# Causal masking of the fourth head pair moved from the Vector engine to a bias matmul plus a Scalar-engine Relu, with the score matmuls regrouped per half

A Trainium2 kernel in raw Bass, reviewed for correctness before it was run.

## The reference

~~~python
import numpy as np
import jax
import jax.numpy as jnp
def _softmax(x, axis=-1):
    return jax.nn.softmax(x, axis=axis)
def _gelu(x):
    return jax.nn.gelu(x, approximate=True)
def _silu(x):
    return jax.nn.silu(x)
def _sigmoid(x):
    return jax.nn.sigmoid(x)
def _layernorm(x, axis=-1, eps=1e-05):
    m = jnp.mean(x, axis=axis, keepdims=True)
    v = jnp.var(x, axis=axis, keepdims=True)
    return (x - m) / jnp.sqrt(v + eps)
def _scatter_add(tgt, idx, src, axis=0):
    return tgt.at[idx].add(src)
def _segment_sum(src, seg, n):
    return jax.ops.segment_sum(src, seg, n)
kernel_name = 'mk_metaformer_d1_conv_nchw512_r4_27f5c6'
def setup_inputs(seed: int=0):
    np.random.seed(seed)
    _w = jnp.asarray
    def _rec_inputs():
        import jax
        import jax.numpy as jnp
        _gk = jax.random.key(seed)
        x = 1.648e-05 + 1 * jax.random.normal(jax.random.fold_in(_gk, 1), (8, 128, 48, 48), jnp.float32)
        return x
    x = _rec_inputs()
    def _L0_conv_setup():
        import jax, jax.numpy as jnp
        import numpy as np
        HEADS = 8
        EMBED = 128
        def _feature(t):
            return jax.nn.elu(t) + 1.0
        def _to_multihead(t, heads):
            n, c, h, w = t.shape
            t = t.reshape(n, heads, c // heads, h * w)
            return jnp.transpose(t, (0, 1, 3, 2))
        def _linear_causal_numerator(Q, K, V):
            n, heads, L, dk = Q.shape
            dv = V.shape[-1]
            Qs = jnp.moveaxis(Q, 2, 0)
            Ks = jnp.moveaxis(K, 2, 0)
            Vs = jnp.moveaxis(V, 2, 0)
            S0 = jnp.zeros((n, heads, dk, dv), Q.dtype)
            def step(S, qkv):
                q, k, v = qkv
                S = S + k[..., :, None] * v[..., None, :]
                o = jnp.einsum('nhk,nhkv->nhv', q, S)
                return (S, o)
            _, outs = jax.lax.scan(step, S0, (Qs, Ks, Vs))
            return jnp.moveaxis(outs, 0, 2)
        key = jax.random.key(seed)
        k0, k1, k2 = jax.random.split(key, 3)
        x = jax.random.normal(k0, (8, 128, 48, 48), dtype=jnp.float32)
        scale = 1.0 / np.sqrt(512.0)
        Wq = jax.random.normal(k1, (128, 128), dtype=jnp.float32) * scale
        bq = jnp.zeros((128,), dtype=jnp.float32)
        Wkv = jax.random.normal(k2, (256, 128), dtype=jnp.float32) * scale
        bkv = jnp.zeros((256,), dtype=jnp.float32)
        return {'x': x, 'Wq': Wq, 'bq': bq, 'Wkv': Wkv, 'bkv': bkv}
    _L0_conv_all = _L0_conv_setup()
    _L0_conv_in = {k: v for k, v in _L0_conv_all.items() if k in ('Wq', 'bq', 'Wkv', 'bkv')}
    del _L0_conv_all
    def _L0_ffn_setup():
        import jax, jax.numpy as jnp
        import numpy as np
        B, C, IN_LEN, OUT_LEN, E, TOP_K, N_I = (1, 2048, 128, 128, 8, 2, 16)
        key = jax.random.key(seed)
        ks = jax.random.split(key, 8)
        w = lambda k, shape, sc=0.02: jax.random.normal(k, shape, dtype=jnp.float32) * sc
        return {'x': jax.random.normal(ks[0], (B, C, IN_LEN), dtype=jnp.float32), 'Ins_tk': jax.random.normal(ks[1], (B, N_I, OUT_LEN), dtype=jnp.float32), 'gate_w': w(ks[2], (IN_LEN, E)), 'expert_w': w(ks[3], (E, IN_LEN, OUT_LEN)), 'expert_b': jnp.zeros((E, OUT_LEN), dtype=jnp.float32), 'gamma_w': w(ks[4], (E, OUT_LEN)), 'beta_w': w(ks[5], (E, OUT_LEN, OUT_LEN)), 'rmod_w': w(ks[6], (OUT_LEN, E))}
    _L0_ffn_all = _L0_ffn_setup()
    _L0_ffn_in = {k: v for k, v in _L0_ffn_all.items() if k in ('Ins_tk', 'gate_w', 'expert_w', 'expert_b', 'gamma_w', 'beta_w', 'rmod_w')}
    del _L0_ffn_all
    return {'x': x, 'L0_conv_Wq': _L0_conv_in['Wq'], 'L0_conv_bq': _L0_conv_in['bq'], 'L0_conv_Wkv': _L0_conv_in['Wkv'], 'L0_conv_bkv': _L0_conv_in['bkv'], 'L0_ffn_Ins_tk': _L0_ffn_in['Ins_tk'], 'L0_ffn_gate_w': _L0_ffn_in['gate_w'], 'L0_ffn_expert_w': _L0_ffn_in['expert_w'], 'L0_ffn_expert_b': _L0_ffn_in['expert_b'], 'L0_ffn_gamma_w': _L0_ffn_in['gamma_w'], 'L0_ffn_beta_w': _L0_ffn_in['beta_w'], 'L0_ffn_rmod_w': _L0_ffn_in['rmod_w']}
def reference(x, L0_conv_Wq, L0_conv_bq, L0_conv_Wkv, L0_conv_bkv, L0_ffn_Ins_tk, L0_ffn_gate_w, L0_ffn_expert_w, L0_ffn_expert_b, L0_ffn_gamma_w, L0_ffn_beta_w, L0_ffn_rmod_w):
    import jax
    import jax.numpy as jnp
    def _L0_conv_ref(x, Wq, bq, Wkv, bkv):
        import jax, jax.numpy as jnp
        import numpy as np
        HEADS = 8
        EMBED = 128
        def _feature(t):
            return jax.nn.elu(t) + 1.0
        def _to_multihead(t, heads):
            n, c, h, w = t.shape
            t = t.reshape(n, heads, c // heads, h * w)
            return jnp.transpose(t, (0, 1, 3, 2))
        def _linear_causal_numerator(Q, K, V):
            n, heads, L, dk = Q.shape
            dv = V.shape[-1]
            Qs = jnp.moveaxis(Q, 2, 0)
            Ks = jnp.moveaxis(K, 2, 0)
            Vs = jnp.moveaxis(V, 2, 0)
            S0 = jnp.zeros((n, heads, dk, dv), Q.dtype)
            def step(S, qkv):
                q, k, v = qkv
                S = S + k[..., :, None] * v[..., None, :]
                o = jnp.einsum('nhk,nhkv->nhv', q, S)
                return (S, o)
            _, outs = jax.lax.scan(step, S0, (Qs, Ks, Vs))
            return jnp.moveaxis(outs, 0, 2)
        n, _, h, w = x.shape
        q = jnp.einsum('nchw,oc->nohw', x, Wq) + bq[None, :, None, None]
        kv = jnp.einsum('nchw,oc->nohw', x, Wkv) + bkv[None, :, None, None]
        K_, V_ = (kv[:, :EMBED], kv[:, EMBED:])
        Q = _feature(_to_multihead(q, HEADS))
        K = _feature(_to_multihead(K_, HEADS))
        V = _to_multihead(V_, HEADS)
        den = 1.0 / (jnp.einsum('nhld,nhld->nhl', Q, jnp.cumsum(K, axis=1)) + 1e-10)
        num = _linear_causal_numerator(Q, K, V)
        out = num * den[..., None]
        out = jnp.transpose(out, (0, 1, 3, 2)).reshape(n, -1, h, w)
        return out
    def _L0_ffn_ref(x, Ins_tk, gate_w, expert_w, expert_b, gamma_w, beta_w, rmod_w):
        import jax, jax.numpy as jnp
        import numpy as np
        B, C, IN_LEN, OUT_LEN, E, TOP_K, N_I = (1, 2048, 128, 128, 8, 2, 16)
        Bx, Cx, L = x.shape
        xf = x.reshape(-1, L)
        ins = Ins_tk[0]
        router_gamma = jnp.mean(ins @ rmod_w, axis=0)
        logits = xf @ gate_w + router_gamma
        probs = jax.nn.softmax(logits.astype(jnp.float32), axis=-1)
        rw, sel = jax.lax.top_k(probs, TOP_K)
        combine = jnp.sum(jax.nn.one_hot(sel, E, dtype=rw.dtype) * rw[..., None], axis=1)
        gam = jnp.mean(ins @ gamma_w.T, axis=0)
        bet = jnp.einsum('nh,ehd->ed', ins, beta_w) / N_I
        eo = jnp.einsum('nl,eld->end', xf, expert_w) + expert_b[:, None, :]
        mod = gam[:, None, None] * eo + bet[:, None, :]
        out = jnp.einsum('ne,end->nd', combine, mod)
        return out.reshape(Bx, Cx, OUT_LEN)
    def _gn(v, G=32, eps=1e-05):
        B_, C_, H_, W_ = v.shape
        g = v.reshape(B_, G, C_ // G, H_, W_)
        m = jnp.mean(g, axis=(2, 3, 4), keepdims=True)
        s = jnp.var(g, axis=(2, 3, 4), keepdims=True)
        return ((g - m) / jnp.sqrt(s + eps)).reshape(v.shape)
    def _ln_c(v, eps=1e-06):
        m = jnp.mean(v, axis=1, keepdims=True)
        s = jnp.var(v, axis=1, keepdims=True)
        return (v - m) / jnp.sqrt(s + eps)
    def _ln_t(v, eps=1e-05):
        m = jnp.mean(v, axis=-1, keepdims=True)
        s = jnp.var(v, axis=-1, keepdims=True)
        return (v - m) / jnp.sqrt(s + eps)
    def _to_tokens(v):
        B_, C_, H_, W_ = v.shape
        return v.reshape(B_, C_, H_ * W_).transpose(0, 2, 1)
    def _from_tokens(t, like):
        B_, C_, H_, W_ = like.shape
        return t.transpose(0, 2, 1).reshape(B_, C_, H_, W_)
    x = x + _L0_conv_ref(_ln_c(x), L0_conv_Wq, L0_conv_bq, L0_conv_Wkv, L0_conv_bkv)
    t = _to_tokens(x)
    t = t + _L0_ffn_ref(_ln_t(t), L0_ffn_Ins_tk, L0_ffn_gate_w, L0_ffn_expert_w, L0_ffn_expert_b, L0_ffn_gamma_w, L0_ffn_beta_w, L0_ffn_rmod_w)
    x = _from_tokens(t, x)
    return x
_drawn_inputs = setup_inputs
def setup_inputs(seed=0):
    import zlib
    import numpy as np
    out = dict(_drawn_inputs(seed))
    spreads = {'L0_conv_bq': (0.0, 0.8), 'L0_conv_bkv': (0.0, 0.1), 'L0_ffn_expert_b': (0.0, 2.0)}
    factors = {'L0_ffn_Ins_tk': 8.0,
     'L0_ffn_gate_w': 8.0,
     'L0_ffn_expert_w': 8.0,
     'L0_ffn_gamma_w': 8.0,
     'L0_ffn_beta_w': 8.0,
     'L0_ffn_rmod_w': 8.0}
    for name, (base, spread) in spreads.items():
        noise = np.random.default_rng([zlib.crc32(name.encode()), seed]).standard_normal(out[name].shape)
        drawn = base * np.exp(spread * noise) if base else spread * noise
        out[name] = jnp.asarray(drawn.astype(out[name].dtype))
    for name, factor in factors.items():
        out[name] = (out[name] * factor).astype(out[name].dtype)
    return out
~~~

## The kernel before

This version passed the check below.

Parts that the change does not touch are left out, as marked.

~~~python
from contextlib import ExitStack
import concourse.bass as bass
from concourse import mybir
F32 = mybir.dt.float32
F32R = mybir.dt.float32r
ALU = mybir.AluOpType
ACT = mybir.ActivationFunctionType
AX = mybir.AxisListType.X
IMAGES, CH, TOKENS = 8, 128, 48 * 48
HEADS, HD = 8, 16
EXPERTS, INSTR = 8, 16
T = 128
U = 4
CHUNKS = TOKENS // T
PAR = IMAGES // U
GROUPS = PAR * CHUNKS
PAIRS = HEADS // 2
WIDE = T + EXPERTS
IN_N = 3
QUAD = 32
HALF_U = U // 2
BIG = 1.0e30
FIRST_WEIGHTS, REST_WEIGHTS = 5, 7
CONSTS = 3 + EXPERTS + 8
FIRST_DVE = 3 + 1 + 4
REST_DVE = 2 + 6 + EXPERTS + 2 + 4
POOL_A = HEADS - 1
POOL_C = 1
POOL_Y = 2 * U
DVE_A = 2
ROUTE = ("logits", "maximum", "ranks", "first rank", "largest", "others", "maximum of others", "sum of exp",
         "equal to it", "its reciprocal", "ranks of others", "softmax", "second rank", "scaled softmax",
         "second largest", "both")
DVE_C = 1 + len(ROUTE)
DVE_Y = 2 * U
class Group:
    def __init__(self, half, par):
        self.half, self.par, self.i = half, par, half * PAR + par
def program(nc, x_d, wq_d, bq_d, wkv_d, bkv_d, ins_d, gate_d, ew_d, eb_d, gamma_d, beta_d, rmod_d, out_d):
    ctx = ExitStack()
    with ctx:
        def sb(name, shape, dtype=F32):
            return ctx.enter_context(nc.sbuf_tensor(name, shape, dtype))
        def ps(name):
            return ctx.enter_context(nc.psum_tensor(name, [128, 512], F32))
        def sem(name):
            return ctx.enter_context(nc.semaphore(name))
        ident = sb("ident", [128, 128])
        tri = sb("tri", [128, T])
        heads_mask = sb("heads_mask", [128, 128])
        parity = sb("parity", [128, 2])
        order = sb("order", [128, U, EXPERTS])
        centre = sb("centre", [128, 128])
        mean_ins = sb("mean_ins", [INSTR, 128])
        minus_half = sb("minus_half", [128, U])
        w_raw = sb("w_raw", [128, 3, 128])
        w_t = sb("w_t", [128, 384])
        w_qkv = sb("w_qkv", [128, 384])
        w_high = sb("w_high", [128, 384], F32R)
        w_low = sb("w_low", [128, 384], F32R)
        b_qkv = sb("b_qkv", [128, 384])
        gate_raw = sb("gate_raw", [128, EXPERTS])
# ... lines 63 to 130 left out
        y = sb("y", [128, PAR, U, 128])
        coef3 = sb("coef3", [128, PAR, U, 3 * QUAD], F32R)
        coef_t = sb("coef_t", [3 * QUAD, PAR, U * T], F32R)
        o = sb("o", [128, PAR, U, T])
        big = [ps(f"big{n}") for n in range(4)]
        bank_t = ps("bank_t")
        bank_p = ps("bank_p")
        bank_q = ps("bank_q")
        bank_n = ps("bank_n")
        names = ("consts setup first_loaded rest_loaded first_pe first_dve rest_pe rest_dve "
                 "xt_done x_high_done x_low_done x_res_done stats1_done rstd1_done proj_done qkv_done ex_done "
                 "feat_done k_first_done v_pad_done qk_done den_done qn_done kt_done k_evac qt_done q_evac "
                 "score_done prob_done kv_done kv_evac state_done inter_done pv_done x1_done "
                 "x1t_done high_done low_done lg_raw_done stats2_done rstd2_done lg_read lgm_done pexp_done "
                 "coef_done coef_high_done coef_low_done scale_done "
                 "y_done y_one_done y_act_done y_dve_done y_sum_done ct_done ct_evac out_done o_done "
                 "dve_s dve_a dve_c dve_y pool_s pool_a pool_c pool_y").split()
        S = {n: sem(n) for n in names}
        x_loaded = [sem(f"x_loaded{b}") for b in range(PAR)]
        stored = [sem(f"stored{b}") for b in range(PAR)]
        def dram(d, g):
            return d[U * g.par:U * g.par + U, :, bass.ds(g.half * T, T)].rearrange("n p t -> p n t")
        def need(eng, name, count):
            if not isinstance(count, int) or count > 0:
                eng.wait_ge(S[name], count)
        def is_first(g):
            return g is not None and isinstance(g.i, int) and g.i == 0
        def steps(eng, step):
            def grp(n):
                return Group(n // PAR, n % PAR) if 0 <= n < GROUPS else None
            first, last = 2, CHUNKS - 2
            for k in range(-2, PAR * first):
# ... lines 163 to 170 left out
        def _(sp):
            def load(g):
                need(sp, "xt_done", g.i - PAR + 1)
                need(sp, "x_low_done", g.i - PAR + 1)
                need(sp, "x_res_done", g.i - PAR + 1)
                sp.dma_start(x[:, g.par], dram(x_d, g)).then_inc(x_loaded[g.par], 16)
# ... lines 177 to 186 left out
            for n, (dst, src) in enumerate(weights):
                sp.dma_start(dst, src).then_inc(S["first_loaded" if n < FIRST_WEIGHTS else "rest_loaded"], 16)
            load(Group(0, 1))
            def step(s, a, b, c, d):
# ... lines 191 to 193 left out
                if a:
                    ahead = Group(a.half + 1, a.par)
                    if not isinstance(ahead.i, int) or ahead.i < GROUPS:
                        load(ahead)
            steps(sp, step)
            for b in range(PAR):
                sp.wait_ge(stored[b], 16 * CHUNKS)
        @block.gpsimd
        def _(pool):
            nc.gpsimd.memset(ident[:], 0.0).then_inc(S["setup"], 1)
            nc.gpsimd.memset(tri[:], 1.0).then_inc(S["setup"], 1)
            nc.gpsimd.memset(heads_mask[:], 1.0).then_inc(S["setup"], 1)
            pool.wait_ge(S["setup"], 3)
            nc.gpsimd.affine_select(out=ident[:], in_=ident[:], compare_op=ALU.not_equal, fill=1.0, base=0,
                                    pattern=[[-1, 128]], channel_multiplier=1).then_inc(S["consts"], 1)
            nc.gpsimd.affine_select(out=tri[:], in_=tri[:], compare_op=ALU.is_ge, fill=0.0, base=0,
                                    pattern=[[1, T]], channel_multiplier=-1).then_inc(S["consts"], 1)
            blocks = heads_mask[:].rearrange("p (h d) -> p h d", d=HD)
            nc.gpsimd.affine_select(out=blocks, in_=blocks, compare_op=ALU.is_ge, fill=0.0, base=0,
                                    pattern=[[-HD, HEADS], [0, HD]], channel_multiplier=1).then_inc(S["setup"], 1)
            pool.wait_ge(S["setup"], 4)
            nc.gpsimd.affine_select(out=blocks, in_=blocks, compare_op=ALU.is_ge, fill=0.0, base=HD - 1,
                                    pattern=[[HD, HEADS], [0, HD]], channel_multiplier=-1).then_inc(S["consts"], 1)
            for e in range(EXPERTS):
                nc.gpsimd.memset(order[:, :, e:e + 1], float(EXPERTS - e)).then_inc(S["consts"], 1)
            nc.gpsimd.memset(mean_ins[:], 1.0 / INSTR).then_inc(S["consts"], 1)
            nc.gpsimd.memset(minus_half[:], -0.5).then_inc(S["consts"], 1)
            nc.gpsimd.memset(eps[:, 0], 1e-6).then_inc(S["consts"], 1)
            nc.gpsimd.memset(eps[:, 1], 1e-5).then_inc(S["consts"], 1)
            nc.gpsimd.memset(v_pad[:], 0.0).then_inc(S["consts"], 1)
            nc.gpsimd.memset(state[:], 0.0).then_inc(S["consts"], 1)
            nc.gpsimd.memset(coef3[:].bitcast(F32), 0.0).then_inc(S["consts"], 1)
            nc.gpsimd.memset(e_bias3[:].bitcast(F32), 0.0).then_inc(S["consts"], 1)
            pool.wait_ge(S["consts"], CONSTS)
            def deviation(done, n, mv, ve, eps_, out, inner, count):
                need(pool, done, n + 1)
                nc.gpsimd.tensor_tensor(ve[:], mv[:, :, 1], eps_, ALU.add).then_inc(S[inner], 1)
                need(pool, inner, count)
                return nc.gpsimd.tensor_tensor(out, ve[:], minus_half[:], ALU.pow)
            def step(s, a, b, c, d):
                if c:
                    p, n = c.par, c.i
                    need(pool, "scale_done", n - 1)
                    deviation("stats2_done", n, mv2[:, p], ve2, eps[:, 1], rstd2[:, p], "pool_c", POOL_C * n + 1)\
                        .then_inc(S["rstd2_done"], 1)
                if d:
                    sum_experts(d, 3)
                if c:
                    p, n = c.par, c.i
                    need(pool, "high_done", n + 1)
                    need(pool, "y_done", 8 * (n - 1))
                    nc.gpsimd.tensor_tensor(x1_low[:, p], x1[:, p], x1_high[:, p].bitcast(F32), ALU.subtract)\
                        .then_inc(S["low_done"], 1)
                if a:
                    p, n = a.par, a.i
                    f = feat[:, p].rearrange("p u (s h d) -> p u s h d", s=2, d=HD)
                    need(pool, "feat_done", 2 * (n + 1))
                    nc.gpsimd.tensor_tensor(k_sum[:, :, 1], f[:, :, 1, 0], f[:, :, 1, 1], ALU.add)\
                        .then_inc(S["pool_a"], 1)
                    for h in range(2, HEADS):
                        need(pool, "pool_a", POOL_A * n + h - 1)
                        nc.gpsimd.tensor_tensor(k_sum[:, :, h], k_sum[:, :, h - 1], f[:, :, 1, h], ALU.add)\
                            .then_inc(S["pool_a"], 1)
                    need(pool, "pool_a", POOL_A * (n + 1))
# ... lines 258 to 266 left out
                if s:
                    need(pool, "x_high_done", s.i + 1)
                    need(pool, "proj_done", U * (s.i - 1))
                    nc.gpsimd.tensor_tensor(x_low[:, s.par], x[:, s.par], x_high[:, s.par].bitcast(F32),
                                            ALU.subtract).then_inc(S["x_low_done"], 1)
                if a:
                    need(pool, "den_done", n + 1)
# ... lines 274 to 285 left out
                if b:
                    need(pool, "kv_evac", b.i + 1)
                    need(pool, "inter_done", b.i + 1)
                    mine = state[:, U * b.par:U * b.par + U]
                    nc.gpsimd.tensor_tensor(mine, mine, kv_new[:], ALU.add).then_inc(S["state_done"], 1)
                if c:
                    sum_experts(c, 2)
            def sum_experts(c, u):
                n, s = c.i, u % 2
                need(pool, "y_act_done", U * n + u + 1)
                if u == 0:
                    need(pool, "out_done", n - 1)
                nc.gpsimd.tensor_tensor(y_act[:, s, 0:2], y_act[:, s, 0:2], y_act[:, s, 2:4], ALU.add)\
                    .then_inc(S["pool_y"], 1)
                need(pool, "pool_y", POOL_Y * n + 2 * u + 1)
                nc.gpsimd.tensor_tensor(y_sum[:, s], y_act[:, s, 0], y_act[:, s, 1], ALU.add)\
                    .then_inc(S["pool_y"], 1)
                need(pool, "pool_y", POOL_Y * n + 2 * u + 2)
                need(pool, "y_dve_done", U * n + u + 1)
                nc.gpsimd.tensor_tensor(y[:, c.par, u], y_sum[:, s], y_dve[:, s], ALU.add)\
                    .then_inc(S["y_sum_done"], 1)
            steps(pool, step)
        @block.scalar
        def _(act):
            def exponentials(a, h):
                need(act, "qkv_done", U * a.i + HALF_U * (h + 1))
                need(act, "feat_done", 2 * (a.i - 1) + h + 1)
                nc.scalar.activation(ex[:, 2 * h:2 * h + 2], qkv[:, a.par, 2 * h:2 * h + 2, 0:256], ACT.Exp,
                                     bias=-1.0).then_inc(S["ex_done"], 1)
            def expert_products(c, u):
                n, s = c.i, u % 2
                need(act, "y_done", 2 * (U * n + u) + 2)
                need(act, "y_dve_done", U * n + u - 1)
                nc.scalar.activation(y_one[:, s], big[2 * s + 1][:, 0:128], ACT.Copy,
                                     scale=scale[:, c.par, u, 4:5]).then_inc(S["y_one_done"], 1)
                need(act, "y_sum_done", U * n + u - 1)
                for e in range(4):
                    last = nc.scalar.activation(y_act[:, s, e], big[2 * s][:, 128 * e:128 * e + 128], ACT.Copy,
                                                scale=scale[:, c.par, u, e:e + 1])
                last.then_inc(S["y_act_done"], 1)
            def step(s, a, b, c, d):
                if c:
                    need(act, "x1_done", c.i + 1)
                    need(act, "y_done", 8 * (c.i - 1))
                    nc.scalar.activation(x1_high[:, c.par], x1[:, c.par], ACT.Copy).then_inc(S["high_done"], 1)
                if a:
                    act.wait_ge(x_loaded[a.par], 16 * (a.half + 1))
                    need(act, "x1_done", a.i - 1)
                    nc.scalar.activation(x_res[:, a.par], x[:, a.par], ACT.Copy).then_inc(S["x_res_done"], 1)
                if b:
                    p = b.par
                    need(act, "qkv_done", U * (b.i + 1))
                    need(act, "pv_done", 2 * (b.i - 1))
                    for e in range(2):
                        v = qkv[:, p, :, 256:384].rearrange("p u (g e d) -> p u g e d", e=2, d=HD)[:, :, :, e]
                        nc.scalar.activation(v_pad[:, p, :, e::2, HD * e:HD * e + HD], v, ACT.Copy)\
                            .then_inc(S["v_pad_done"], 1)
                if c:
                    need(act, "stats2_done", c.i + 1)
                    need(act, "lg_read", c.i)
                    wide = bank_n[:, 0:WIDE * IN_N].rearrange("p (u t) -> p u t", t=WIDE)
                    nc.scalar.activation(lg_raw[:, 0:IN_N], wide[:, :, T:WIDE], ACT.Copy)\
                        .then_inc(S["lg_raw_done"], 1)
                    nc.scalar.activation(lg_raw[:, IN_N], bank_t[:, T:WIDE], ACT.Copy).then_inc(S["lg_raw_done"], 1)
                if a:
                    exponentials(a, 0)
                if c:
                    need(act, "lgm_done", c.i + 1)
                    need(act, "coef_done", c.i)
                    nc.scalar.activation(pexp[:], lgm[:], ACT.Exp).then_inc(S["pexp_done"], 1)
                if a:
                    exponentials(a, 1)
                    need(act, "feat_done", 2 * (a.i + 1))
                    need(act, "qk_done", a.i)
                    nc.scalar.activation(k_sum[:, :, 0], feat[:, a.par, :, 128:128 + HD], ACT.Copy)\
                        .then_inc(S["k_first_done"], 1)
                if a:
                    p, n = a.par, a.i
                    need(act, "kt_done", n + 1)
                    need(act, "score_done", 8 * (n - 1))
                    for e, dst in ((0, k_even), (1, k_odd)):
                        nc.scalar.activation(dst[:, p].rearrange("p u t -> p (u t)"), bank_t[:], ACT.Copy,
                                             scale=parity[:, e:e + 1]).then_inc(S["k_evac"], 1)
                if s:
                    act.wait_ge(x_loaded[s.par], 16 * (s.half + 1))
                    need(act, "proj_done", U * (s.i - 1))
                    nc.scalar.activation(x_high[:, s.par], x[:, s.par], ACT.Copy).then_inc(S["x_high_done"], 1)
# ... lines 373 to 382 left out
                if a:
                    need(act, "qt_done", a.i + 1)
                    need(act, "inter_done", a.i - 1)
                    nc.scalar.activation(q_t[:, a.par].rearrange("p u t -> p (u t)"), bank_q[:], ACT.Copy)\
                        .then_inc(S["q_evac"], 1)
                if c:
                    expert_products(c, 2)
                    need(act, "ct_done", c.i + 1)
                    need(act, "out_done", c.i - 1)
                    nc.scalar.activation(coef_t[:, c.par], bank_p[0:3 * QUAD, :], ACT.Copy).then_inc(S["ct_evac"], 1)
                    expert_products(c, 3)
            act.wait_ge(S["consts"], CONSTS)
            act.wait_ge(S["first_dve"], FIRST_DVE)
            steps(act, step)
        @block.vector
        def _(dve):
            tt, stt = nc.vector.tensor_tensor, nc.vector.scalar_tensor_tensor
            def first_weights():
                dve.wait_ge(S["consts"], 3)
                nc.vector.tensor_scalar(centre[:], ident[:], -1.0 / CH, None, ALU.add).then_inc(S["first_dve"], 1)
                for e in range(2):
                    blocks = heads_mask[:].rearrange("p (g e d) -> p e g d", e=2, d=HD)[:, e, :, 0]
# ... lines 405 to 417 left out
            def rest_of_weights():
# ... lines 419 to 422 left out
                copy = nc.vector.tensor_copy
                dve.wait_ge(S["consts"], CONSTS)
                dve.wait_ge(S["rest_loaded"], 16 * REST_WEIGHTS)
                dve.wait_ge(S["rest_pe"], 1)
# ... lines 427 to 453 left out
            def stats(units, parts, out, chain, count):
# ... lines 455 to 461 left out
                return last
            def causal(b, half, pairs):
                need(dve, "pv_done", 2 * (b.i - 1) + half + 1)
                for g in pairs:
                    need(dve, "score_done", 8 * b.i + 4 * half + g + 1)
                    tt(probs[:, half, g].rearrange("p u e t -> p (u e) t"),
                       big[g][:].rearrange("p (n t) -> p n t", t=T),
                       tri[:].unsqueeze(1).broadcast_to([128, 2 * HALF_U, T]), ALU.mult).then_inc(S["prob_done"], 1)
            def project(a, u):
                need(dve, "proj_done", U * a.i + u + 1)
                stt(qkv[:, a.par, u], (bank_p, bank_q)[u % 2][:, 0:384], rstd1[:, a.par, u:u + 1], b_qkv[:],
                    ALU.mult, ALU.add).then_inc(S["qkv_done"], 1)
            def features(a, h):
                need(dve, "ex_done", 2 * a.i + h + 1)
# ... lines 476 to 553 left out
            def weigh(c, u, e, count):
# ... lines 555 to 566 left out
                stt(y_dve[:, s], out, w, so_far, ALU.mult, ALU.add)\
                    .then_inc(S["y_dve_done" if e == 2 else "dve_y"], 1)
            def weigh_two(c):
                for e in range(3):
# ... lines 571 to 575 left out
            def residual(d):
                need(dve, "out_done", d.i + 1)
                if not isinstance(d.half, int) or d.half > 0:
                    dve.wait_ge(stored[d.par], 16 * d.half)
                tt(o[:, d.par].rearrange("p u t -> p (u t)"), bank_q[:],
                   x1[:, d.par].rearrange("p u t -> p (u t)"), ALU.add).then_inc(S["o_done"], 1)
# ... lines 582 to 590 left out
            def key_values(b):
                need(dve, "kv_done", b.i + 1)
                need(dve, "state_done", b.i)
                tt(kv_new[:], bank_p[:].rearrange("p (u d) -> p u d", u=U),
                   heads_mask[:].unsqueeze(1).broadcast_to([128, U, 128]), ALU.mult).then_inc(S["kv_evac"], 1)
            def attention(b):
                need(dve, "pv_done", 2 * (b.i + 1))
                need(dve, "x_res_done", b.i + 1)
                need(dve, "y_done", 8 * (b.i - 1))
                tt(x1[:, b.par].rearrange("p u t -> p (u t)"), bank_n[:],
                   x_res[:, b.par].rearrange("p u t -> p (u t)"), ALU.add).then_inc(S["x1_done"], 1)
            def step(s, a, b, c, d):
                if b:
                    causal(b, 0, (0,))
                if a:
                    need(dve, "rstd1_done", a.i + 1)
                    need(dve, "kv_done", a.i - 1)
                    need(dve, "v_pad_done", 2 * (a.i - 1))
                    project(a, 0)
                if c:
                    need(dve, "x1t_done", c.i + 1)
                    units = [bank_n[:, WIDE * u:WIDE * u + T] for u in range(IN_N)] + [bank_t[:, 0:T]]
                    stats(units, bn2, mv2[:, c.par], "dve_c", DVE_C * c.i + 1).then_inc(S["stats2_done"], 1)
                if b:
                    causal(b, 0, (1,))
                if a:
                    project(a, 1)
                if b:
                    causal(b, 0, (2,))
                if a:
                    project(a, 2)
                if b:
                    causal(b, 0, (3,))
                if a:
                    need(dve, "qn_done", a.i - 1)
                    features(a, 0)
                if c:
                    routing(c, "product")
                if a:
                    project(a, 3)
                if c:
                    routing(c, "logits", "maximum", "under")
                if c:
                    routing(c, "ranks")
                if b:
                    causal(b, 1, (0,))
                if c:
                    routing(c, "first rank", "largest")
# ... lines 639 to 644 left out
                if b:
                    causal(b, 1, (1,))
                if c:
                    routing(c, "maximum of others", "sum of exp", "equal to it", "its reciprocal",
                            "ranks of others")
                if b:
                    key_values(b)
                if c:
                    routing(c, "softmax", "second rank", "scaled softmax", "second largest")
                if b:
                    causal(b, 1, (2,))
                if c:
                    routing(c, "both", "scale", "coef")
                if d:
                    residual(d)
                if b:
                    causal(b, 1, (3,))
                if a:
                    denominators(a)
                if c:
                    weigh_two(c)
                if s:
                    need(dve, "xt_done", s.i + 1)
                    units = [bank_t[:, T * u:T * u + T] for u in range(U)]
                    stats(units, bn, mv1[:, s.par], "dve_s", s.i + 1).then_inc(S["stats1_done"], 1)
                if b:
                    attention(b)
                if c:
                    weigh(c, 2, 0, None)
# ... lines 674 to 681 left out
        def _(pe):
            mm, transpose = nc.tensor.matmul, nc.tensor.transpose
            def first_weights():
                pe.wait_ge(S["consts"], 1)
                pe.wait_ge(S["first_loaded"], 16 * FIRST_WEIGHTS)
                for n in range(3):
                    last = transpose(bank_t[:, 128 * n:128 * n + 128], w_raw[:, n], ident[:])
                last.then_inc(S["first_pe"], 1)
                pe.wait_ge(S["first_dve"], 4)
                mm(bank_t[:, 0:384], centre[:], w_t[:], start=True, stop=True).then_inc(S["first_pe"], 1)
                pe.wait_ge(S["first_dve"], FIRST_DVE)
            def rest_of_weights():
                pe.wait_ge(S["consts"], CONSTS)
                pe.wait_ge(S["rest_loaded"], 16 * REST_WEIGHTS)
                transpose(bank_n[:, 0:EXPERTS], gamma_raw[:], ident[0:EXPERTS, 0:EXPERTS])
                mm(bank_n[:, 128:256], ins[:], mean_ins[:], start=True, stop=True).then_inc(S["rest_pe"], 1)
                for n in range(2):
                    mm(big[n][:], centre[:], e_raw[:, 4 * n:4 * n + 4], start=True, stop=True)
                mm(big[2][:, 0:EXPERTS], centre[:], gate_raw[:], start=True, stop=True)
                pe.wait_ge(S["rest_dve"], 2)
                mm(big[2][:, EXPERTS:2 * EXPERTS], ins_mean[:], gamma_t[:], start=True, stop=True)
                mm(big[2][:, 2 * EXPERTS:3 * EXPERTS], ins_mean[:], rmod[:], start=True, stop=True)
                for e in range(EXPERTS):
                    at = 3 * EXPERTS + e
                    mm(big[2][:, at:at + 1], beta_raw[:, e], ins_mean[:, 0:1], start=True, stop=True)
                mm(big[3][0:EXPERTS, 0:1], gamma_t[:], ins_mean[:, 0:1], start=True, stop=True)\
                    .then_inc(S["rest_pe"], 1)
                pe.wait_ge(S["rest_dve"], 7)
                transpose(bank_n[0:EXPERTS, 0:128], beta_t[:], ident[:]).then_inc(S["rest_pe"], 1)
            def scores(b, half, g):
                p = b.par
                if half == 0:
                    need(pe, "y_dve_done" if g % 2 else "y_act_done", U * (b.i - 1) - 1 + g // 2)
                    need(pe, "prob_done", 8 * b.i)
                else:
                    need(pe, "prob_done", 8 * b.i + g + 1)
                rows = slice(32 * g, 32 * g + 32)
                for v in range(HALF_U):
                    u = HALF_U * half + v
                    for e, k in ((0, k_even), (1, k_odd)):
                        at = T * (2 * v + e)
                        last = mm(big[g][:, at:at + T], k[rows, p, u], q_t[rows, p, u], start=True, stop=True)
                last.then_inc(S["score_done"], 1)
            def values(b, half):
                p = b.par
                need(pe, "prob_done", 8 * b.i + 4 * (half + 1))
                for v in range(HALF_U):
                    u = HALF_U * half + v
                    for e in range(2):
                        for g in range(PAIRS):
                            last = mm(bank_n[32 * g:32 * g + 32, T * u:T * u + T], v_pad[:, p, u, 2 * g + e],
                                      probs[:, half, g, v, e], start=False, stop=(e == 1), skip_group_check=True)
                last.then_inc(S["pv_done"], 1)
            def project(a, u):
                out = (bank_p, bank_q)[u % 2][:, 0:384]
                mm(out, x_high[:, a.par, u], w_high[:], start=True, stop=False)
                mm(out, x_high[:, a.par, u], w_low[:], start=False, stop=False)
                mm(out, x_low[:, a.par, u], w_high[:], start=False, stop=True).then_inc(S["proj_done"], 1)
            def experts(b, c, u, half):
                bank = 2 * (u % 2) + half
                if b and u < 2:
                    need(pe, "prob_done", 8 * b.i + 4 + bank + 1)
                else:
                    need(pe, "y_dve_done" if half else "y_act_done", U * c.i + u - 1)
                w = slice(4 * half, 4 * half + 4)
                mm(big[bank][:], x1_high[:, c.par, u], e_high[:, w], start=True, stop=False)
                mm(big[bank][:], x1_high[:, c.par, u], e_low[:, w], start=False, stop=False)
                mm(big[bank][:], x1_low[:, c.par, u], e_high[:, w], start=False, stop=True)\
                    .then_inc(S["y_done"], 1)
            def x_transposed(s):
                pe.wait_ge(x_loaded[s.par], 16 * (s.half + 1))
                need(pe, "k_evac", 2 * s.i)
                for u in range(U):
                    last = transpose(bank_t[:, T * u:T * u + T], x[:, s.par, u], ident[:])
                last.then_inc(S["xt_done"], 1)
            def x1_transposed(a, c):
                need(pe, "x1_done", c.i + 1)
                if a:
                    need(pe, "stats1_done", a.i + 1)
                else:
                    need(pe, "lg_raw_done", 2 * c.i)
                for u in range(U):
                    out = bank_n[:, WIDE * u:WIDE * (u + 1)] if u < IN_N else bank_t[:, 0:WIDE]
                    last = mm(out, x1[:, c.par, u], id_gate[:], start=True, stop=True)
                last.then_inc(S["x1t_done"], 1)
            def k_transposed(a, c):
# ... lines 768 to 770 left out
                for u in range(U):
                    last = transpose(bank_t[:, T * u:T * u + T], feat[:, a.par, u, 128:256], ident[:])
                last.then_inc(S["kt_done"], 1)
            def q_transposed(a, d):
                need(pe, "qn_done", a.i + 1)
                need(pe, "qkv_done", U * (a.i + 1))
                if d:
                    need(pe, "o_done", d.i + 1)
                for u in range(U):
                    last = transpose(bank_q[:, T * u:T * u + T], qn[:, u], ident[:])
                last.then_inc(S["qt_done"], 1)
            def output(a, b, d):
# ... lines 783 to 790 left out
                for u in range(U):
                    last = mm(bank_q[:, T * u:T * u + T], y[:, p, u], ident[:], start=False, stop=(u == U - 1),
                              is_transpose=True, skip_group_check=True)
                last.then_inc(S["out_done"], 1)
            def key_values(a, b, c):
                p = b.par
                if a:
                    need(pe, "qkv_done", U * a.i + 3)
                elif c:
                    need(pe, "ct_evac", c.i)
                for u in range(U):
                    last = mm(bank_p[:, 128 * u:128 * u + 128], feat[:, p, u, 128:256], qkv[:, p, u, 256:384],
                              start=True, stop=True)
                last.then_inc(S["kv_done"], 1)
            def from_state(b, c):
                p, n = b.par, b.i
                if c:
                    need(pe, "lg_raw_done", 2 * c.i + 1)
                need(pe, "state_done", n - 1)
                for u in range(U):
                    last = mm(bank_n[:, T * u:T * u + T], state[:, U * p + u], q_t[:, p, u],
                              start=(u == 0), stop=False, skip_group_check=True)
                last.then_inc(S["inter_done"], 1)
                need(pe, "v_pad_done", 2 * (n + 1))
            def coef_transposed(b, c):
                need(pe, "coef_low_done", c.i + 1)
                if b:
                    need(pe, "kv_evac", b.i + 1)
                else:
                    need(pe, "ct_evac", c.i)
                for u in range(U):
                    last = transpose(bank_p[0:3 * QUAD, T * u:T * u + T], coef3[:, c.par, u].bitcast(F32), ident[:])
                last.then_inc(S["ct_done"], 1)
            def step(s, a, b, c, d):
                if is_first(b):
                    pe.wait_ge(S["rest_dve"], REST_DVE)
                if b:
                    need(pe, "k_evac", 2 * (b.i + 1))
                    need(pe, "q_evac", b.i + 1)
                for g in range(PAIRS):
                    if b:
                        scores(b, 0, g)
                    if a:
                        if g == 0:
                            need(pe, "x_low_done", a.i + 1)
                            need(pe, "kv_evac", a.i - 1)
                            need(pe, "ct_evac", a.i - 2)
                        elif g == 1:
                            need(pe, "q_evac", a.i)
                        else:
                            need(pe, "qkv_done", U * a.i + g - 1)
                        project(a, g)
                    if c and g == 0:
                        x1_transposed(a, c)
                if is_first(a):
                    rest_of_weights()
                if b:
                    from_state(b, c)
                    scores(b, 1, 0)
                    values(b, 0)
                    scores(b, 1, 1)
                    key_values(a, b, c)
                    scores(b, 1, 2)
                if a:
                    k_transposed(a, c)
                if d:
                    output(a, b, d)
                if b:
                    scores(b, 1, 3)
                if c:
                    need(pe, "low_done", c.i + 1)
                    experts(b, c, 0, 0)
                    experts(b, c, 0, 1)
                    experts(b, c, 1, 0)
                if s:
                    x_transposed(s)
                if c:
                    experts(b, c, 1, 1)
                if b:
                    values(b, 1)
                if c:
# ... lines 872 to 881 left out
_NAMES = ["x", "L0_conv_Wq", "L0_conv_bq", "L0_conv_Wkv", "L0_conv_bkv", "L0_ffn_Ins_tk", "L0_ffn_gate_w",
          "L0_ffn_expert_w", "L0_ffn_expert_b", "L0_ffn_gamma_w", "L0_ffn_beta_w", "L0_ffn_rmod_w"]
def kernel(**inputs):
    import numpy as np
    import concourse.bacc as bacc
    from concourse.bass_utils import run_bass_kernel_spmd
    nc = bacc.Bacc("TRN2", target_bir_lowering=False, num_devices=1)
    arrays, args = {}, []
    for name in _NAMES:
# ... lines 891 to 894 left out
        args.append(nc.dram_tensor("in_" + name, a.shape, mybir.dt.from_np(a.dtype), kind="ExternalInput").ap())
    out = nc.dram_tensor("out", (IMAGES, CH, TOKENS), F32, kind="ExternalOutput").ap()
# ... lines 897 to 900 left out
~~~

## The change

The Vector engine masks every score bank by multiplying with `tri`; this version takes one of the four head pairs off it. For pair 3 a bf16 identity matmul first puts 0 or -3e38 into the bank, the score matmuls accumulate on top, and ScalarE evacuates with Relu, which leaves causal scores unchanged and turns the rest into zero. The score matmuls of a half are issued together, with the four 32-row groups interleaved so that they can overlap in the PE array. Semaphore counts are recast around three Vector pairs and a new `prob_act_done`.

~~~diff
--- before.py
+++ after.py
@@ -2,8 +2,9 @@
 import concourse.bass as bass
 from concourse import mybir
 F32 = mybir.dt.float32
 F32R = mybir.dt.float32r
+BF16 = mybir.dt.bfloat16
 ALU = mybir.AluOpType
 ACT = mybir.ActivationFunctionType
 AX = mybir.AxisListType.X
 IMAGES, CH, TOKENS = 8, 128, 48 * 48
@@ -19,10 +20,12 @@
 IN_N = 3
 QUAD = 32
 HALF_U = U // 2
 BIG = 1.0e30
+OFF = -3.0e38
+DVE_PAIRS = PAIRS - 1
 FIRST_WEIGHTS, REST_WEIGHTS = 5, 7
-CONSTS = 3 + EXPERTS + 8
+CONSTS = 3 + EXPERTS + 8 + 1 + 2 * HALF_U
 FIRST_DVE = 3 + 1 + 4
 REST_DVE = 2 + 6 + EXPERTS + 2 + 4
 POOL_A = HEADS - 1
 POOL_C = 1
@@ -46,8 +49,11 @@
         def sem(name):
             return ctx.enter_context(nc.semaphore(name))
         ident = sb("ident", [128, 128])
         tri = sb("tri", [128, T])
+        acausal = sb("acausal", [128, T])
+        acausal_wide = sb("acausal_wide", [128, 2 * HALF_U * T], BF16)
+        ident_16 = sb("ident_16", [128, 128], BF16)
         heads_mask = sb("heads_mask", [128, 128])
         parity = sb("parity", [128, 2])
         order = sb("order", [128, U, EXPERTS])
         centre = sb("centre", [128, 128])
@@ -139,9 +145,9 @@
         bank_n = ps("bank_n")
         names = ("consts setup first_loaded rest_loaded first_pe first_dve rest_pe rest_dve "
                  "xt_done x_high_done x_low_done x_res_done stats1_done rstd1_done proj_done qkv_done ex_done "
                  "feat_done k_first_done v_pad_done qk_done den_done qn_done kt_done k_evac qt_done q_evac "
-                 "score_done prob_done kv_done kv_evac state_done inter_done pv_done x1_done "
+                 "score_done prob_done prob_act_done kv_done kv_evac state_done inter_done pv_done x1_done "
                  "x1t_done high_done low_done lg_raw_done stats2_done rstd2_done lg_read lgm_done pexp_done "
                  "coef_done coef_high_done coef_low_done scale_done "
                  "y_done y_one_done y_act_done y_dve_done y_sum_done ct_done ct_evac out_done o_done "
                  "dve_s dve_a dve_c dve_y pool_s pool_a pool_c pool_y").split()
@@ -202,19 +208,26 @@
         def _(pool):
             nc.gpsimd.memset(ident[:], 0.0).then_inc(S["setup"], 1)
             nc.gpsimd.memset(tri[:], 1.0).then_inc(S["setup"], 1)
             nc.gpsimd.memset(heads_mask[:], 1.0).then_inc(S["setup"], 1)
-            pool.wait_ge(S["setup"], 3)
+            nc.gpsimd.memset(acausal[:], 0.0).then_inc(S["setup"], 1)
+            pool.wait_ge(S["setup"], 4)
             nc.gpsimd.affine_select(out=ident[:], in_=ident[:], compare_op=ALU.not_equal, fill=1.0, base=0,
                                     pattern=[[-1, 128]], channel_multiplier=1).then_inc(S["consts"], 1)
             nc.gpsimd.affine_select(out=tri[:], in_=tri[:], compare_op=ALU.is_ge, fill=0.0, base=0,
                                     pattern=[[1, T]], channel_multiplier=-1).then_inc(S["consts"], 1)
             blocks = heads_mask[:].rearrange("p (h d) -> p h d", d=HD)
             nc.gpsimd.affine_select(out=blocks, in_=blocks, compare_op=ALU.is_ge, fill=0.0, base=0,
                                     pattern=[[-HD, HEADS], [0, HD]], channel_multiplier=1).then_inc(S["setup"], 1)
-            pool.wait_ge(S["setup"], 4)
+            nc.gpsimd.affine_select(out=acausal[:], in_=acausal[:], compare_op=ALU.is_ge, fill=OFF, base=0,
+                                    pattern=[[1, T]], channel_multiplier=-1).then_inc(S["setup"], 1)
+            pool.wait_ge(S["setup"], 6)
+            pool.wait_ge(S["consts"], 1)
             nc.gpsimd.affine_select(out=blocks, in_=blocks, compare_op=ALU.is_ge, fill=0.0, base=HD - 1,
                                     pattern=[[HD, HEADS], [0, HD]], channel_multiplier=-1).then_inc(S["consts"], 1)
+            nc.gpsimd.tensor_copy(ident_16[:], ident[:]).then_inc(S["consts"], 1)
+            for n in range(2 * HALF_U):
+                nc.gpsimd.tensor_copy(acausal_wide[:, T * n:T * n + T], acausal[:]).then_inc(S["consts"], 1)
             for e in range(EXPERTS):
                 nc.gpsimd.memset(order[:, :, e:e + 1], float(EXPERTS - e)).then_inc(S["consts"], 1)
             nc.gpsimd.memset(mean_ins[:], 1.0 / INSTR).then_inc(S["consts"], 1)
             nc.gpsimd.memset(minus_half[:], -0.5).then_inc(S["consts"], 1)
@@ -322,8 +335,14 @@
                 for e in range(4):
                     last = nc.scalar.activation(y_act[:, s, e], big[2 * s][:, 128 * e:128 * e + 128], ACT.Copy,
                                                 scale=scale[:, c.par, u, e:e + 1])
                 last.then_inc(S["y_act_done"], 1)
+            def causal(b, half):
+                g = PAIRS - 1
+                need(act, "pv_done", 2 * (b.i - 1) + half + 1)
+                need(act, "score_done", 8 * b.i + 4 * (half + 1))
+                nc.scalar.activation(probs[:, half, g].rearrange("p u e t -> p (u e t)"), big[g][:], ACT.Relu)\
+                    .then_inc(S["prob_act_done"], 1)
             def step(s, a, b, c, d):
                 if c:
                     need(act, "x1_done", c.i + 1)
                     need(act, "y_done", 8 * (c.i - 1))
@@ -339,8 +358,9 @@
                     for e in range(2):
                         v = qkv[:, p, :, 256:384].rearrange("p u (g e d) -> p u g e d", e=2, d=HD)[:, :, :, e]
                         nc.scalar.activation(v_pad[:, p, :, e::2, HD * e:HD * e + HD], v, ACT.Copy)\
                             .then_inc(S["v_pad_done"], 1)
+                    causal(b, 0)
                 if c:
                     need(act, "stats2_done", c.i + 1)
                     need(act, "lg_read", c.i)
                     wide = bank_n[:, 0:WIDE * IN_N].rearrange("p (u t) -> p u t", t=WIDE)
@@ -352,8 +372,10 @@
                 if c:
                     need(act, "lgm_done", c.i + 1)
                     need(act, "coef_done", c.i)
                     nc.scalar.activation(pexp[:], lgm[:], ACT.Exp).then_inc(S["pexp_done"], 1)
+                if b:
+                    causal(b, 1)
                 if a:
                     exponentials(a, 1)
                     need(act, "feat_done", 2 * (a.i + 1))
                     need(act, "qk_done", a.i)
@@ -618,10 +640,8 @@
                 if b:
                     causal(b, 0, (2,))
                 if a:
                     project(a, 2)
-                if b:
-                    causal(b, 0, (3,))
                 if a:
                     need(dve, "qn_done", a.i - 1)
                     features(a, 0)
                 if c:
@@ -656,10 +676,8 @@
                 if c:
                     routing(c, "both", "scale", "coef")
                 if d:
                     residual(d)
-                if b:
-                    causal(b, 1, (3,))
                 if a:
                     denominators(a)
                 if c:
                     weigh_two(c)
@@ -707,25 +725,33 @@
                 mm(big[3][0:EXPERTS, 0:1], gamma_t[:], ins_mean[:, 0:1], start=True, stop=True)\
                     .then_inc(S["rest_pe"], 1)
                 pe.wait_ge(S["rest_dve"], 7)
                 transpose(bank_n[0:EXPERTS, 0:128], beta_t[:], ident[:]).then_inc(S["rest_pe"], 1)
-            def scores(b, half, g):
+            def scores(b, half):
                 p = b.par
                 if half == 0:
-                    need(pe, "y_dve_done" if g % 2 else "y_act_done", U * (b.i - 1) - 1 + g // 2)
-                    need(pe, "prob_done", 8 * b.i)
+                    need(pe, "y_act_done", U * (b.i - 1))
+                    need(pe, "y_dve_done", U * (b.i - 1))
+                    need(pe, "prob_done", 2 * DVE_PAIRS * b.i)
+                    need(pe, "prob_act_done", 2 * b.i)
                 else:
-                    need(pe, "prob_done", 8 * b.i + g + 1)
-                rows = slice(32 * g, 32 * g + 32)
+                    need(pe, "prob_done", 2 * DVE_PAIRS * b.i + DVE_PAIRS)
+                    need(pe, "prob_act_done", 2 * b.i + 1)
+                mm(big[PAIRS - 1][:], ident_16[:], acausal_wide[:], start=True, stop=False, skip_group_check=True)
                 for v in range(HALF_U):
                     u = HALF_U * half + v
                     for e, k in ((0, k_even), (1, k_odd)):
                         at = T * (2 * v + e)
-                        last = mm(big[g][:, at:at + T], k[rows, p, u], q_t[rows, p, u], start=True, stop=True)
-                last.then_inc(S["score_done"], 1)
+                        for g in range(PAIRS):
+                            rows = slice(32 * g, 32 * g + 32)
+                            last = mm(big[g][:, at:at + T], k[rows, p, u], q_t[rows, p, u],
+                                      start=(g < DVE_PAIRS), stop=True, skip_group_check=(g >= DVE_PAIRS))
+                            if v == HALF_U - 1 and e == 1:
+                                last.then_inc(S["score_done"], 1)
             def values(b, half):
                 p = b.par
-                need(pe, "prob_done", 8 * b.i + 4 * (half + 1))
+                need(pe, "prob_done", 2 * DVE_PAIRS * b.i + DVE_PAIRS * (half + 1))
+                need(pe, "prob_act_done", 2 * b.i + half + 1)
                 for v in range(HALF_U):
                     u = HALF_U * half + v
                     for e in range(2):
                         for g in range(PAIRS):
@@ -738,10 +764,12 @@
                 mm(out, x_high[:, a.par, u], w_low[:], start=False, stop=False)
                 mm(out, x_low[:, a.par, u], w_high[:], start=False, stop=True).then_inc(S["proj_done"], 1)
             def experts(b, c, u, half):
                 bank = 2 * (u % 2) + half
-                if b and u < 2:
-                    need(pe, "prob_done", 8 * b.i + 4 + bank + 1)
+                if b and u < 2 and bank < DVE_PAIRS:
+                    need(pe, "prob_done", 2 * DVE_PAIRS * b.i + DVE_PAIRS + bank + 1)
+                elif b and u < 2:
+                    need(pe, "prob_act_done", 2 * b.i + 2)
                 else:
                     need(pe, "y_dve_done" if half else "y_act_done", U * c.i + u - 1)
                 w = slice(4 * half, 4 * half + 4)
                 mm(big[bank][:], x1_high[:, c.par, u], e_high[:, w], start=True, stop=False)
@@ -826,38 +854,33 @@
                     pe.wait_ge(S["rest_dve"], REST_DVE)
                 if b:
                     need(pe, "k_evac", 2 * (b.i + 1))
                     need(pe, "q_evac", b.i + 1)
-                for g in range(PAIRS):
-                    if b:
-                        scores(b, 0, g)
-                    if a:
-                        if g == 0:
-                            need(pe, "x_low_done", a.i + 1)
-                            need(pe, "kv_evac", a.i - 1)
-                            need(pe, "ct_evac", a.i - 2)
-                        elif g == 1:
-                            need(pe, "q_evac", a.i)
-                        else:
-                            need(pe, "qkv_done", U * a.i + g - 1)
-                        project(a, g)
-                    if c and g == 0:
-                        x1_transposed(a, c)
+                if b:
+                    scores(b, 0)
+                if c:
+                    x1_transposed(a, c)
+                if a:
+                    need(pe, "x_low_done", a.i + 1)
+                    need(pe, "kv_evac", a.i - 1)
+                    need(pe, "ct_evac", a.i - 2)
+                    project(a, 0)
+                    need(pe, "q_evac", a.i)
+                    project(a, 1)
+                    for u in range(2, U):
+                        need(pe, "qkv_done", U * a.i + u - 1)
+                        project(a, u)
                 if is_first(a):
                     rest_of_weights()
                 if b:
                     from_state(b, c)
-                    scores(b, 1, 0)
+                    scores(b, 1)
                     values(b, 0)
-                    scores(b, 1, 1)
                     key_values(a, b, c)
-                    scores(b, 1, 2)
                 if a:
                     k_transposed(a, c)
                 if d:
                     output(a, b, d)
-                if b:
-                    scores(b, 1, 3)
                 if c:
                     need(pe, "low_done", c.i + 1)
                     experts(b, c, 0, 0)
                     experts(b, c, 0, 1)
~~~

## The check

The check is the build for the chip, then a run in the instruction-level simulator with its race detector on. The run must end, and the outputs must be finite and agree with the reference within bounds. The ways it can end:

A. it passes
B. a data race: two accesses to the same memory (SBUF, PSUM or DRAM) that nothing orders, a PSUM bank conflict among them
C. a semaphore race: a wait that different increments can meet, or an increment or clear that is not ordered with a wait and can change what the wait sees
D. deadlock or hang: instructions wait on each other for ever, whether the build finds the cycle, the simulator stops, or the run times out
E. NaN or inf turns up in an output or on the way
F. wrong values: finite, but they differ from the reference by more than the check allows
G. a read of memory that was never written or still holds another tile's data, or an access out of bounds
H. the build refuses the kernel: no space, an operand or instruction that the hardware rules do not allow, or a check of the builder such as low-precision accumulation
I. the chip stops the program with an error

## The review, before the run

**Accumulation in `big[3]`.** The bias matmul has `start=True` over all 512 columns, so it sets every written-bit of the bank. Pair 3's four score matmuls then use `start=(g < DVE_PAIRS)`, which is False, so they add. The other pairs' `start=True` matmuls go to other banks and clear nothing here; the PSUM page makes the cleared region one bank. Each slice ends with `stop=True`. `from_state` and `values` already use this open-then-close pattern with `skip_group_check` on `bank_n`.

**Mask and numerics.** `acausal` keeps 0 where t - p >= 0, the same predicate as `tri`. -3.0e38 rounds to about -3.004e38 in bf16, below the bf16 maximum of about 3.39e38. Off-diagonal products are signed zeros. Adding a score to -3e38 stays finite. The reference's Q and K features are elu + 1, hence positive, and the normaliser is positive, so Relu is the identity on causal scores. Columns `T * (2 * v + e)` match the `(u e t)` view that ScalarE writes.

**score_done.** Each `scores(b, half)` increments once per g on the last (v, e), in order g = 0..3, so 4 per half and 8 per group. VectorE waits for 8i+4·half+g+1 and ScalarE for 8i+4(half+1), the pair 3 increment. The TensorE page says matmuls complete in program order, so interleaved row groups do not disturb the count. The `k_even`/`k_odd` reuse wait 8(n-1) still holds.

**prob_done and prob_act_done.** VectorE now makes six `causal` calls per group and ScalarE two. `scores(b, 0)` needs 6i and 2i; `scores(b, 1)` and `values(b, 0)` need 6i+3 and 2i+1. `values(b, 1)` needs 6i+6 and 2i+2. `experts` waits for 6i+3+bank+1 on banks 0–2 and 2i+2 on bank 3. All agree.

**Bank reuse.** `scores(b, 0)` waits for `y_act_done` and `y_dve_done` at U(i-1), every product of the previous step. The `y_one` read precedes `y_act_done` in ScalarE order. ScalarE's write to `probs` waits for `pv_done` 2(i-1)+half+1, the last read of that slot.

**Constants.** `setup` gets 4 memsets, then 2 selects, against waits of 4 and 6. `consts` receives 3+1+4+8+8 = 24, which equals `CONSTS`. Its first three increments remain `ident`, `tri`, `heads_mask`, so the partial waits of 1 and 3 keep their meaning. `ident_16` is copied after `pool.wait_ge(S["consts"], 1)` and the wide mask after `setup` 6. TensorE waits for `CONSTS` in `rest_of_weights`, before the first b.

**Deadlock, the least trusted place.** `scores(b, 0)` now leads the TensorE step, and all its waits are met by previous-step work. The old `causal(b, 0, (3,))` position shows that VectorE's last `y_dve_done` already came in an earlier step.

ScalarE's `causal(b, 1)` sits before `exponentials(a, 1)`, so features and `k_transposed` now depend on `scores(b, 1)`. TensorE issues that before `k_transposed`. It needs `lg_raw_done`, `v_pad_done` and the half 0 masks, all earlier on their engines. `pexp` before it waits on VectorE after `project(a, 3)`, whose matmul precedes `from_state`. No cycle closes.

**TensorE reorder.** `x1_transposed` now precedes `project(a, 0)`, with its own `x1_done` and `stats1_done` waits covering `bank_n` and `bank_t`. The `bank_p` and `bank_q` waits are unchanged: u - 1 gives the old g - 1.

**Build.** bf16 operands are [128,128] and [128,512], one bank of output. New SBUF is under 2 KiB per partition. One semaphore is added, about 69 in all. Relu shares the exp table set. The remaining doubt is a left-out line that waits on `prob_done` with an old count; none of the visible structure calls for one.

A 87%, B 3%, C 2%, D 3%, E 1%, F 2%, G 0.5%, H 1%, I 0.5%.

Forecast: A.

## The result

The version passed the check. It also gave the right result on a Trainium2 chip.

## Why

**Mask and accumulation in one bank.** For pair 3, `mm(big[PAIRS - 1][:], ident_16[:], acausal_wide[:], start=True, stop=False, ...)` writes all 512 columns before any score. The four pair 3 score matmuls follow on the same engine with `start=(g < DVE_PAIRS)`, which is False for g = 3, so they add. The starting matmuls of pairs 0 to 2 go to `big[0]` to `big[2]` and cannot reopen bank 3. With `start=True` on pair 3, the mask would be replaced by raw scores, and Relu would pass the acausal ones (not run).

**The constant.** `OFF = -3.0e38` rounds to about -3.004e38 in bf16, which is finite. The identity multiplies most of it by zero, and zero times a finite number stays zero. Rounded to nearest, the lowest finite fp32 number would become minus infinity in bf16, and zero times that is NaN (not run). Where the mask is 0 the score is added to 0, so the causal scores keep their value.

**Relu as the mask.** Relu leaves a causal score alone only if it is not negative. The reference makes Q and K as `elu(t) + 1.0` and divides by a sum of their products. The lines that form them in the kernel are left out, but the pass agrees.

**score_done.** `if v == HALF_U - 1 and e == 1:` gives one increment per g, in the order 0 to 3: four per half and eight per group. VectorE waits for g + 1 within the half. ScalarE waits for `8 * b.i + 4 * (half + 1)`, which is pair 3's own increment. The unchanged reuse wait on `k_even` and `k_odd`, `score_done` at `8 * (n - 1)`, keeps its meaning. One increment per half after the loop would leave ScalarE short in group 0 (not run).

**prob_done and prob_act_done.** A group gives six and two increments. The waits on these two semaphores in `scores`, `values` and `experts` all follow `2 * DVE_PAIRS * b.i` and `2 * b.i`. Had `values` kept `8 * b.i + 4 * (half + 1)`, group 0 would need 8 in half 1 while only six arrive. TensorE would stop at `values(b, 1)`, and the next two increments depend on the next group's `scores(b, 0)`, which stands later in TensorE's code (not run).

**Bank reuse.** `scores(b, 0)` waits for both `y_act_done` and `y_dve_done` at `U * (b.i - 1)`, which covers the last expert products read from all four banks. Half 1 waits for three Vector evacuations and one Scalar evacuation. In a step that has a `b`, bank 3 first goes to `experts` after `prob_act_done` reaches `2 * b.i + 2`.

**Order across engines.** ScalarE's `causal(b, 1)` stands after `pexp`, which needs `lgm_done`. The lines that give `lgm_done` are left out; VectorE's call of `routing` with "logits" stands after `project(a, 3)`, and TensorE issues that projection before `scores(b, 1)`. As far as the printed lines show, TensorE reaches `scores(b, 1)` without needing anything that stands after `causal(b, 1)` on ScalarE in the same step. If `scores(b, 1)` stood after `k_transposed`, the features that ScalarE feeds behind `causal(b, 1)` could close a cycle (not run).

**Constants.** `setup` receives four memsets and two selects, against waits of 4 and 6. `consts` receives 24, which is `CONSTS`. `ident`, `tri` and `heads_mask` remain its first three increments.

The evidence does not settle whether the change is faster. No run isolates any single wait, so these are readings of the code that the pass agrees with.

## On a chip

By the Trainium skill, "PSUM — Partial Sum Buffer", matmul writes from different row tiles of one tiling mode into one bank and quadrant at the same time collide, with an error or silently wrong sums; nothing shown says that the simulator models overlapping row groups. The code keeps the score matmuls of row group g in `big[g]`; the bias matmul, which uses all 128 rows, also writes `big[3]`. The version gave the right result on a chip. How that overlap behaves in other runs, and its timing, rest on nothing shown.

## The review in hindsight

The forecast of A was right. The deciding step was the recount: "VectorE now makes six `causal` calls per group and ScalarE two", followed by each wait compared with six and two. The argument about deadlock also used the printed code well: the old place of `causal(b, 0, (3,))` on VectorE, with no `weigh` printed before it in the step, shows that VectorE's expert products of group `b.i - 2` stand in an earlier step of its code.

There is one real gap. The review treated the interleaving as a question of counting: "interleaved row groups do not disturb the count". It had noted that the other pairs' matmuls go to other banks, but used that for the written-bits and did not ask whether row groups that overlap in the array write the same bank. The answer is in `mm(big[g][:, at:at + T], k[rows, p, u], ...)`, where `rows` and the bank share the index g, so score matmuls of different row groups write different banks. The bias matmul is the exception to look at: it uses all four row groups and writes `big[3]` just before the scores of row group 3 do. That line deserved a sentence, since the regrouping exists to let these matmuls overlap.

## What to carry to other kernels

When work moves from one engine to another, recount the old semaphore per group and compare every wait on it, including those that only guard reuse of a buffer. When a bias matmul opens a bank, check that no other matmul starts there until the group is closed and that the constant stays finite in the narrower dtype. When matmuls of different row groups in one tiling mode are interleaved, check that no two groups write the same bank and quadrant without a wait or an explicit drain between them.
